# Reordered start-up of the cross-attention and FFN kernel: split key-weight load, earlier first transpose, new PSUM bank order, and moved work in the first pipeline steps

A Trainium2 kernel in raw Bass, reviewed for correctness before it was run.

## The reference

~~~python
import numpy as np
import jax
import jax.numpy as jnp
def _softmax(x, axis=-1):
    return jax.nn.softmax(x, axis=axis)
def _gelu(x):
    return jax.nn.gelu(x, approximate=True)
def _silu(x):
    return jax.nn.silu(x)
def _sigmoid(x):
    return jax.nn.sigmoid(x)
def _layernorm(x, axis=-1, eps=1e-05):
    m = jnp.mean(x, axis=axis, keepdims=True)
    v = jnp.var(x, axis=axis, keepdims=True)
    return (x - m) / jnp.sqrt(v + eps)
def _scatter_add(tgt, idx, src, axis=0):
    return tgt.at[idx].add(src)
def _segment_sum(src, seg, n):
    return jax.ops.segment_sum(src, seg, n)
kernel_name = 'mk_xattn_ffn_d1_seqx_r4_242909'
def setup_inputs(seed: int=0):
    np.random.seed(seed)
    _w = jnp.asarray
    def _rec_inputs():
        import jax
        import jax.numpy as jnp
        _rk = jax.random.key(seed)
        x = 7.22e-05 + 1 * jax.random.normal(jax.random.fold_in(_rk, 1), (4, 1024, 256), jnp.float32)
        _lenS = 1024 - jax.random.randint(jax.random.fold_in(_rk, 7), (4,), 0, max(1, 1024 // 4) + 1, jnp.int32)
        _lenS2 = 77 - jax.random.randint(jax.random.fold_in(_rk, 8), (4,), 0, max(1, 77 // 4) + 1, jnp.int32)
        _ctx_1024P = jax.random.normal(jax.random.fold_in(_rk, 11), (4, 16, 256), jnp.float32)
        _ctx_1024c = jax.random.dirichlet(jax.random.fold_in(_rk, 511), 0.3 * jnp.ones((16,), jnp.float32), (4, 77))
        _ctx_1024t = jnp.einsum('bsk,bkd->bsd', _ctx_1024c, _ctx_1024P)
        _ctx_1024t = _ctx_1024t * jax.lax.rsqrt(jnp.mean(jnp.square(_ctx_1024t)) + 1e-12) * 0.953939
        ctx_1024 = 4.13588e-05 + 0.999923 * (_ctx_1024t + 0.3 * jax.random.normal(jax.random.fold_in(_rk, 611), (4, 77, 256), jnp.float32))
        fside_1x16xSxS2_0 = 8.74812e-05 + 1.00005 * jax.random.normal(jax.random.fold_in(_rk, 12), (1, 16, 1024, 77), jnp.float32)
        _validS = jnp.arange(1024)[None, :] < _lenS[:, None]
        _validS2 = jnp.arange(77)[None, :] < _lenS2[:, None]
        _causal = jnp.tril(jnp.ones((1024, 1024), dtype=bool))
        mask_Bx1x1xS2_ff0 = jnp.where(jnp.ones((4, 1, 1, 77), dtype=bool), 0.0, -1000000000.0).astype(jnp.float32)
        return (x, ctx_1024, fside_1x16xSxS2_0, mask_Bx1x1xS2_ff0)
    x, ctx_1024, fside_1x16xSxS2_0, mask_Bx1x1xS2_ff0 = _rec_inputs()
    def _L0_xattn_setup():
        import jax, jax.numpy as jnp
        import numpy as np
        HIDDEN = 256
        NUM_HEADS = 16
        HEAD_DIM = 64
        key = jax.random.key(seed)
        ks = jax.random.split(key, 8)
        B, Sq, Skv = (4, 512, 512)
        scale = 1.0 / np.sqrt(HIDDEN)
        inp = {'q_hidden_states': jax.random.normal(ks[0], (B, Sq, HIDDEN), jnp.float32), 'kv_hidden_states': jax.random.normal(ks[1], (B, Skv, HIDDEN), jnp.float32), 'attention_bias': jax.random.normal(ks[2], (1, NUM_HEADS, Sq, Skv), jnp.float32), 'attention_mask': jnp.zeros((B, 1, 1, Skv), jnp.float32), 'Wq': jax.random.normal(ks[3], (HIDDEN, NUM_HEADS * HEAD_DIM), jnp.float32) * scale, 'Wk': jax.random.normal(ks[4], (HIDDEN, NUM_HEADS * HEAD_DIM), jnp.float32) * scale, 'Wv': jax.random.normal(ks[5], (HIDDEN, NUM_HEADS * HEAD_DIM), jnp.float32) * scale, 'Wo': jax.random.normal(ks[6], (NUM_HEADS * HEAD_DIM, HIDDEN), jnp.float32) * scale}
        return inp
    _L0_xattn_all = _L0_xattn_setup()
    _L0_xattn_in = {k: v for k, v in _L0_xattn_all.items() if k in ('Wq', 'Wk', 'Wv', 'Wo')}
    del _L0_xattn_all
    def _L0_ffn_setup():
        import jax, jax.numpy as jnp
        import numpy as np
        import math
        BETA = 0.9
        THRESHOLD = 1.0
        NUM_STEPS = 5
        ALPHA = 2.0
        @jax.custom_vjp
        def spike_fn(u):
            return (u > 0).astype(u.dtype)
        def _spike_fwd(u):
            return (spike_fn(u), u)
        def _spike_bwd(u, g):
            s = jnp.pi / 2.0 * ALPHA * u
            return (g * (ALPHA / 2.0) / (1.0 + s * s),)
        spike_fn.defvjp(_spike_fwd, _spike_bwd)
        key = jax.random.key(seed)
        k1, k2, k3 = jax.random.split(key, 3)
        n_embd = 256
        x = jax.random.normal(k1, (4, 512, n_embd), dtype=jnp.float32)
        W_fc = jax.random.normal(k2, (4 * n_embd, n_embd), dtype=jnp.float32) / math.sqrt(n_embd)
        W_proj = jax.random.normal(k3, (n_embd, 4 * n_embd), dtype=jnp.float32) / math.sqrt(4 * n_embd)
        return {'x': x, 'W_fc': W_fc, 'W_proj': W_proj}
    _L0_ffn_all = _L0_ffn_setup()
    _L0_ffn_in = {k: v for k, v in _L0_ffn_all.items() if k in ('W_fc', 'W_proj')}
    del _L0_ffn_all
    return {'x': x, 'ctx_1024': ctx_1024, 'fside_1x16xSxS2_0': fside_1x16xSxS2_0, 'mask_Bx1x1xS2_ff0': mask_Bx1x1xS2_ff0, 'L0_xattn_Wq': _L0_xattn_in['Wq'], 'L0_xattn_Wk': _L0_xattn_in['Wk'], 'L0_xattn_Wv': _L0_xattn_in['Wv'], 'L0_xattn_Wo': _L0_xattn_in['Wo'], 'L0_ffn_W_fc': _L0_ffn_in['W_fc'], 'L0_ffn_W_proj': _L0_ffn_in['W_proj']}
def reference(x, ctx_1024, fside_1x16xSxS2_0, mask_Bx1x1xS2_ff0, L0_xattn_Wq, L0_xattn_Wk, L0_xattn_Wv, L0_xattn_Wo, L0_ffn_W_fc, L0_ffn_W_proj):
    import jax
    import jax.numpy as jnp
    def _L0_xattn_ref(q_hidden_states, kv_hidden_states, attention_bias, attention_mask, Wq, Wk, Wv, Wo):
        import jax, jax.numpy as jnp
        import numpy as np
        HIDDEN = 256
        NUM_HEADS = 16
        HEAD_DIM = 64
        B, Sq, D = q_hidden_states.shape
        Skv = kv_hidden_states.shape[1]
        H, Dh = (NUM_HEADS, HEAD_DIM)
        q = (q_hidden_states @ Wq).reshape(B, Sq, H, Dh)
        k = (kv_hidden_states @ Wk).reshape(B, Skv, H, Dh)
        v = (kv_hidden_states @ Wv).reshape(B, Skv, H, Dh)
        bias = attention_bias + attention_mask
        scores = jnp.einsum('bqhd,bkhd->bhqk', q, k) + bias
        probs = jax.nn.softmax(scores, axis=-1)
        attn = jnp.einsum('bhqk,bkhd->bqhd', probs, v)
        attn = attn.reshape(B, Sq, H * Dh)
        return attn @ Wo
    def _L0_ffn_ref(x, W_fc, W_proj):
        import jax, jax.numpy as jnp
        import numpy as np
        import math
        BETA = 0.9
        THRESHOLD = 1.0
        NUM_STEPS = 5
        ALPHA = 2.0
        @jax.custom_vjp
        def spike_fn(u):
            return (u > 0).astype(u.dtype)
        def _spike_fwd(u):
            return (spike_fn(u), u)
        def _spike_bwd(u, g):
            s = jnp.pi / 2.0 * ALPHA * u
            return (g * (ALPHA / 2.0) / (1.0 + s * s),)
        spike_fn.defvjp(_spike_fwd, _spike_bwd)
        h = jnp.square(jax.nn.relu(jnp.einsum('bsd,fd->bsf', x, W_fc)))
        y = jnp.einsum('bsf,df->bsd', h, W_proj)
        def step(mem, _):
            reset = jax.lax.stop_gradient(spike_fn(mem - THRESHOLD))
            mem_new = BETA * mem + y - reset * THRESHOLD
            spk = spike_fn(mem_new - THRESHOLD)
            return (mem_new, spk)
        mem0 = jnp.zeros_like(y)
        _, spks = jax.lax.scan(step, mem0, None, length=NUM_STEPS)
        return jnp.sum(spks, axis=0) / NUM_STEPS
    x = x + _L0_xattn_ref(_layernorm(x, axis=-1), ctx_1024, fside_1x16xSxS2_0, mask_Bx1x1xS2_ff0, L0_xattn_Wq, L0_xattn_Wk, L0_xattn_Wv, L0_xattn_Wo)
    x = x + _L0_ffn_ref(_layernorm(x, axis=-1), L0_ffn_W_fc, L0_ffn_W_proj)
    return x
_drawn_inputs = setup_inputs
def setup_inputs(seed=0):
    import zlib
    import numpy as np
    out = dict(_drawn_inputs(seed))
    spreads = {}
    factors = {}
    for name, (base, spread) in spreads.items():
        noise = np.random.default_rng([zlib.crc32(name.encode()), seed]).standard_normal(out[name].shape)
        drawn = base * np.exp(spread * noise) if base else spread * noise
        out[name] = jnp.asarray(drawn.astype(out[name].dtype))
    for name, factor in factors.items():
        out[name] = (out[name] * factor).astype(out[name].dtype)
    return out
~~~

## The kernel before

This version passed the check below.

Parts that the change does not touch are left out, as marked.

~~~python
from contextlib import ExitStack
import numpy as np
import concourse.bass as bass
from concourse import mybir
ALU = mybir.AluOpType
ACT = mybir.ActivationFunctionType
F32 = mybir.dt.float32
F32R = mybir.dt.float32r
AX_X = mybir.AxisListType.X
P = 128
B, SEQ, D = 4, 1024, 256
H, DH, KV = 16, 64, 77
F = 1024
HK = H * KV
DC = D // P
FC = F // P
PAIRS = B // 2 * SEQ // P
HALF = PAIRS // 2
HP = H * DH // P
CHUNKS = -(-HK // P)
LAST = HK - (CHUNKS - 1) * P
BANK = 512
EPS = 1e-5
BETA, THRESHOLD, NUM_STEPS = 0.9, 1.0, 5
SCORE_COLS = [(c, min(c + BANK, HK)) for c in range(0, HK, BANK)]
CHUNK_GROUPS = [range(c, min(c + 4, CHUNKS)) for c in range(0, CHUNKS, 4)]
PER_BANK = BANK // (2 * KV)
HEAD_GROUPS = [range(i, min(i + PER_BANK, HP)) for i in range(0, HP, PER_BANK)]
FOLD_STEPS = [(c, r, heads) for c in range(DC) for r in range(2) for heads in HEAD_GROUPS]
FOLDS, PER_CHUNK = len(FOLD_STEPS), len(FOLD_STEPS) // DC
PASSES = [(0, 0), (0, 1), (1, 0)]
def spike_count(y):
    one, beta = np.float32(THRESHOLD), np.float32(BETA)
    mem, count = np.float32(0), 0
    for _ in range(NUM_STEPS):
        reset = np.float32(mem - one > 0)
        mem = beta * mem + y - reset * one
        count += int(mem - one > 0)
    return count
def spike_thresholds():
    found = []
    for count in range(1, NUM_STEPS + 1):
        below, above = (int(np.float32(v).view(np.int32)) for v in (0.125, 2.0))
        while above - below > 1:
            middle = (below + above) // 2
            if spike_count(np.int32(middle).view(np.float32)) >= count:
                above = middle
            else:
                below = middle
        found.append(float(np.int32(below).view(np.float32)))
    return found
def build(nc, x, ctxT, bias, mask, wqT, wk, wv, wo, wfcT, wpT, out):
    theta = spike_thresholds()
    with ExitStack() as ctx:
        def sb(name, shape, dt=F32):
            return ctx.enter_context(nc.sbuf_tensor(name, shape, dt))
        def psum(name, cols):
            return ctx.enter_context(nc.psum_tensor(name, [P, cols], F32))
        def sem(name):
            return ctx.enter_context(nc.semaphore(name))
# ... lines 61 to 85 left out
        with ExitStack() as early:
            def tmp(name, shape):
                return early.enter_context(nc.sbuf_tensor(name, shape, F32))
            wkv_sb = tmp("wkv_sb", [P, 2, DC, H * DH])
            ctxT_sb = tmp("ctxT_sb", [P, DC, B * KV])
            kT0 = tmp("kT0", [P, HP, 2 * KV])
            vT0 = tmp("vT0", [P, HP, 2 * KV])
            wfc_raw = tmp("wfc_raw", [P, DC, F])
            wp_raw = tmp("wp_raw", [P, FC, D])
        pT_hl = sb("pT_hl", [P, 2, CHUNKS * P], F32R)
        hT_hl = sb("hT_hl", [P, 2, FC, 2 * P], F32R)
        x2T_hl = sb("x2T_hl", [P, 2, DC, 2 * P], F32R)
        relu_sb = sb("relu_sb", [P, 2, BANK])
        x_res = sb("x_res", [P, 2, D])
        x1 = sb("x1", [P, 2, D])
        x1_old = sb("x1_old", [P, 2, D])
        spikes = sb("spikes", [P, 2, D])
        kT, vT = [kT0, kT1], [vT0, vT1]
        vw_stage = wkv_sb[:, :, :, :].rearrange("p w c n -> p (w c n)")[:, 0:2 * HK]
        ps_fold = psum("ps_fold", 4 * BANK)
        ps_s, ps_x = ps_fold[:, 0:3 * BANK], ps_fold[:, 3 * BANK:4 * BANK]
        ps_t = [psum("ps_t0", BANK), psum("ps_t1", BANK)]
        ps_o = psum("ps_o", BANK)
        ps_y = psum("ps_y", BANK)
        v_banks = [ps_t[0][:, :], ps_t[1][:, :], ps_o[:, :], ps_y[:, :]]
        k_banks = [ps_s[:, 0:BANK], ps_s[:, BANK:2 * BANK], ps_s[:, 2 * BANK:3 * BANK], ps_x[:, :]] + v_banks
        ctx_loaded, wk_loaded, wv_loaded = sem("ctx_loaded"), sem("wk_loaded"), sem("wv_loaded")
        wqT_loaded, wo_loaded, mask_loaded = sem("wqT_loaded"), sem("wo_loaded"), sem("mask_loaded")
        wfc_loaded, wp_loaded = sem("wfc_loaded"), sem("wp_loaded")
        blank_ready, ident_ready, power_ready = sem("blank_ready"), sem("ident_ready"), sem("power_ready")
        kv_psum = sem("kv_psum")
        kv_even = sem("kv_even")
        kv_odd = sem("kv_odd")
        fold_psum = sem("fold_psum")
        a_hi_done = sem("a_hi_done")
        fold_read = sem("fold_read")
        vw_psum = sem("vw_psum")
        vw_hi_done = sem("vw_hi_done")
        vw_split = sem("vw_split")
        w_hi_done = sem("w_hi_done")
        w_split = sem("w_split")
        x_loaded, bias_loaded, res_loaded = sem("x_loaded"), sem("bias_loaded"), sem("res_loaded")
        out_stored = sem("out_stored")
        ln_step = [sem("ln_step_x"), sem("ln_step_x1")]
# ... lines 130 to 133 left out
        xT_psum, x2T_psum = sem("xT_psum"), sem("x2T_psum")
        xT_hi, x2T_hi = sem("xT_hi"), sem("x2T_hi")
        xT_split, x2T_split = sem("xT_split"), sem("x2T_split")
        scores_psum = sem("scores_psum")
        masked = sem("masked")
# ... lines 139 to 159 left out
        block = ctx.enter_context(nc.Block())
        def wait(eng, s, value):
            if not isinstance(value, int) or value > 0:
                eng.wait_ge(s, value)
        def f32(ap):
            return ap.bitcast(F32)
        def fold_bank(n):
            return ps_fold[:, n % 4 * BANK:n % 4 * BANK + BANK]
        def in_bank(n):
            heads = FOLD_STEPS[n][2]
            return fold_bank(n)[:, 0:len(heads) * 2 * KV].rearrange("p (i b k) -> p b i k", b=2, k=KV)
        def in_heads(ap, n):
            _, r, heads = FOLD_STEPS[n]
            return ap.rearrange("p b (i r k) -> p r b i k", r=2, k=KV)[:, r, :, heads.start:heads.stop, :]
        def chunks(bank, group):
            return bank[:, 0:len(group) * P].rearrange("p (n q) -> p n q", q=P)
        def per_head(ap):
            return ap.rearrange("p (h k) -> p h k", k=KV)
        def stages(j):
            if not isinstance(j, int):
                return True, True, True, True
            return j < PAIRS, 0 <= j - 1 < PAIRS, 0 <= j - 2 < PAIRS, 0 <= j - 3 < PAIRS
        @block.sync
        def _(sp):
            sp.dma_start(ctxT_sb[:, :, :], ctxT.rearrange("(c p) n -> p c n", p=P)).then_inc(ctx_loaded, 16)
            sp.dma_start(wkv_sb[:, 0, :, :], wk.rearrange("(c p) n -> p c n", p=P)).then_inc(wk_loaded, 16)
            sp.dma_start(wqT_sb[:, :, :], wqT.rearrange("(c p) n -> p c n", p=P)).then_inc(wqT_loaded, 16)
            sp.dma_start(x_in[:, :, :], x[0]).then_inc(x_loaded, 16)
            sp.dma_start(mask_sb[:, :, :], mask.partition_broadcast(P)).then_inc(mask_loaded, 16)
            sp.dma_start(bias_sb[:, :], bias[0]).then_inc(bias_loaded, 16)
            sp.dma_start(wkv_sb[:, 1, :, :], wv.rearrange("(c p) n -> p c n", p=P)).then_inc(wv_loaded, 16)
            sp.dma_start(wo_sb[:, :, :], wo.rearrange("(c p) n -> p c n", p=P)).then_inc(wo_loaded, 16)
            sp.dma_start(wfc_raw[:, :, :], wfcT.rearrange("(c p) n -> p c n", p=P)).then_inc(wfc_loaded, 16)
            sp.dma_start(wp_raw[:, :, :], wpT.rearrange("(c p) n -> p c n", p=P)).then_inc(wp_loaded, 16)
            def load_bias(j, q):
                wait(sp, masked, 2 * j)
                sp.dma_start(bias_sb[:, :], bias[q]).then_inc(bias_loaded, 16)
            def load_x(j):
                wait(sp, xn_ready, j)
                sp.dma_start(x_in[:, :, :], x[j]).then_inc(x_loaded, 16)
            def load_residual(p):
                wait(sp, x1_ready, 2 * p)
                if isinstance(p, int) and p == 0:
                    sp.wait_ge(w_split, 2)
                sp.dma_start(x_res[:, :, :], x[p]).then_inc(res_loaded, 16)
            def store(k):
                sp.wait_ge(out_ready, k + 1)
                sp.dma_start(out[k], spikes[:, :, :]).then_inc(out_stored, 16)
            def step(j, q):
                score, value, _, spike = stages(j)
                if score:
                    load_bias(j, q)
                if value:
                    load_residual(j - 1)
                if not isinstance(j, int) or j + 1 < PAIRS:
                    load_x(j + 1)
                if spike:
# ... lines 217 to 220 left out
            step(3, 3)
            with sp.Fori(4, HALF) as j:
                step(j, j)
            step(HALF, 0)
            with sp.Fori(HALF + 1, PAIRS - 1) as j:
                step(j, j - HALF)
            step(PAIRS - 1, HALF - 1)
            step(PAIRS, None)
            step(PAIRS + 1, None)
            step(PAIRS + 2, None)
            sp.wait_ge(out_stored, 16 * PAIRS)
        @block.tensor
        def _(pe):
            def product(dst, lhs, rhs, first, last):
                for n, (i, k) in enumerate(PASSES):
                    ins = nc.tensor.matmul(dst, lhs(i), rhs(k), start=first and n == 0,
                                           stop=last and n == len(PASSES) - 1)
                return ins
            def key_values(w, banks, first):
                for n in range(HP):
                    if n >= len(banks):
                        before = first + n - len(banks)
                        pe.wait_ge(kv_odd if before % 2 else kv_even, before // 2 + 1)
                    for c in range(DC):
                        ins = nc.tensor.matmul(banks[n % len(banks)][:, 0:B * KV], wkv_sb[:, w, c, n * P:n * P + P],
                                               ctxT_sb[:, c, :], start=c == 0, stop=c == DC - 1)
                    ins.then_inc(kv_psum, 1)
            def fold_product(done, n, left, right):
                c, r, heads = FOLD_STEPS[n]
                wait(pe, fold_read, done + n - 3)
                rows = slice(r * DH, r * DH + DH)
                for i, pair in enumerate(heads):
                    ins = nc.tensor.matmul(fold_bank(n)[:, i * 2 * KV:(i + 1) * 2 * KV],
                                           left[rows, pair, c * P:c * P + P], right[rows, pair, :],
                                           start=True, stop=True)
                ins.then_inc(fold_psum, 1)
            def fold_a(s):
                if s == 0:
                    pe.wait_ge(wqT_loaded, 16)
                    pe.wait_ge(kv_even, HP // 2)
                    pe.wait_ge(kv_odd, HP // 2)
                else:
                    pe.wait_ge(biased, 2 * HALF)
                    pe.wait_ge(xT_split, HALF + 1)
                for n in range(FOLDS):
                    fold_product(2 * s * FOLDS, n, wqT_sb, kT[s])
                pe.wait_ge(fold_read, (2 * s + 1) * FOLDS)
            def turn_vw(s, dc):
                pe.wait_ge(fold_read, (2 * s + 1) * FOLDS + (dc + 1) * PER_CHUNK)
                for b in range(2):
                    for g, group in enumerate(CHUNK_GROUPS):
# ... lines 272 to 278 left out
                        ins.then_inc(vw_psum, 1)
            def fold_vw(s):
                if s == 0:
                    pe.wait_ge(wo_loaded, 16)
                    pe.wait_ge(kv_even, HP)
                    pe.wait_ge(kv_odd, HP)
                    pe.wait_ge(biased, 2)
                    pe.wait_ge(xT_split, 2)
                else:
                    pe.wait_ge(biased, 2 * HALF + 2)
                    pe.wait_ge(xT_split, HALF + 2)
                for n in range(PER_CHUNK + 4):
                    fold_product((2 * s + 1) * FOLDS, n, wo_sb, vT[s])
# ... lines 292 to 299 left out
                if s == 1:
                    pe.wait_ge(vw_split, 8 * len(CHUNK_GROUPS))
            def turn_x(dst_ready):
                for c in range(DC):
# ... lines 304 to 306 left out
                ins.then_inc(dst_ready, 1)
            def turn_x_in(j):
                pe.wait_ge(xn_ready, j + 1)
                if isinstance(j, int) and j == 0:
                    pe.wait_ge(ident_ready, 1)
                if not isinstance(j, int) or j >= 3:
                    pe.wait_ge(x2T_split, j - 2)
                elif j:
                    pe.wait_ge(xT_split, j)
                turn_x(xT_psum)
            def turn_x1(m):
                pe.wait_ge(x2n_ready, m + 1)
                if isinstance(m, int):
                    pe.wait_ge(xT_split, min(m + 3, PAIRS))
                else:
                    pe.wait_ge(xT_split, m + 3)
                turn_x(x2T_psum)
            def scores(j, t, n):
                if n == 0:
                    pe.wait_ge(xT_split, j + 1)
                    wait(pe, biased, 2 * j + t)
                lo, hi = SCORE_COLS[n]
# ... lines 329 to 350 left out
            def ffn_up(m, u, bank):
                if u == 0:
                    pe.wait_ge(x2T_split, m + 1)
                    if isinstance(m, int) and m == 0:
                        pe.wait_ge(w_split, 2)
                for f in (2 * u, 2 * u + 1):
                    for c in range(DC):
                        ins = product(ps_t[bank][:, f % 2 * 2 * P:f % 2 * 2 * P + 2 * P],
                                      lambda i: wfc_hl[:, i, c, f * P:f * P + P],
                                      lambda k: x2T_hl[:, k, c, :], c == 0, c == DC - 1)
                ins.then_inc(h_psum, 1)
            def ffn_down(m):
                wait(pe, out_ready, m)
                for t in range(2):
                    for f in range(FC):
                        if t == 0 and f % 2 == 0:
                            pe.wait_ge(h_split, 4 * m + f // 2 + 1)
                        ins = product(ps_y[:, t * D:t * D + D], lambda i: hT_hl[:, i, f, t * P:t * P + P],
                                      lambda k: wp_hl[:, k, f, :], f == 0, f == FC - 1)
                ins.then_inc(y_psum, 1)
            def step(j):
                score, value, ffn, _ = stages(j)
                p, m = j - 1, j - 2
                if ffn:
                    turn_x1(m)
                if value:
                    if isinstance(j, int) and p == 0:
                        pe.wait_ge(vw_split, 4 * len(CHUNK_GROUPS))
                    if not isinstance(j, int) or m > 0:
                        wait(pe, relu_done, 4 * m)
                    wait(pe, pT_split, 6 * p)
                    turn_probs(p, 0, 0, 0)
                    turn_probs(p, 0, 1, 1)
                if score:
                    scores(j, 0, 0)
                if value:
                    pe.wait_ge(pT_split, 6 * p + 1)
                    turn_probs(p, 0, 2, 0)
                if score:
                    scores(j, 0, 1)
                    scores(j, 0, 2)
                if ffn:
                    if value:
                        pe.wait_ge(pT_split, 6 * p + 2)
                    else:
                        pe.wait_ge(relu_done, 4 * m)
                    ffn_up(m, 0, 1)
                if value:
                    values(p, 0)
                if ffn:
                    if value:
                        pe.wait_ge(pT_split, 6 * p + 3)
                    ffn_up(m, 1, 0)
                if value:
                    if ffn:
                        pe.wait_ge(relu_done, 4 * m + 1)
                    turn_probs(p, 1, 0, 1)
                if score:
                    scores(j, 1, 0)
                if value:
                    if ffn:
                        pe.wait_ge(relu_done, 4 * m + 2)
                    turn_probs(p, 1, 1, 0)
                if score:
                    scores(j, 1, 1)
                if value:
                    pe.wait_ge(pT_split, 6 * p + 4)
                    turn_probs(p, 1, 2, 1)
                if score:
                    scores(j, 1, 2)
                if ffn:
# ... lines 422 to 425 left out
                    ffn_up(m, 2, 0)
                if not isinstance(j, int) or j + 1 < PAIRS:
                    turn_x_in(j + 1)
                if ffn:
                    if value:
                        pe.wait_ge(pT_split, 6 * p + 6)
                    else:
                        pe.wait_ge(relu_done, 4 * m + 1)
                    ffn_up(m, 3, 1)
                if value:
                    values(p, 1)
                if ffn:
                    ffn_down(m)
            def loops():
                step(1)
                step(2)
                step(3)
                with pe.Fori(4, HALF) as j:
                    step(j)
                fold_a(1)
                step(HALF)
                fold_vw(1)
                with pe.Fori(HALF + 1, PAIRS - 1) as j:
                    step(j)
                step(PAIRS - 1)
                step(PAIRS)
                step(PAIRS + 1)
            pe.wait_ge(ctx_loaded, 16)
            pe.wait_ge(wk_loaded, 16)
            key_values(0, k_banks, 0)
            fold_a(0)
            turn_x_in(0)
            step(0)
            pe.wait_ge(wv_loaded, 16)
            key_values(1, v_banks, HP)
            fold_vw(0)
            loops()
        @block.scalar
        def _(act):
            def copy(dst, src):
                return nc.scalar.activation(dst, src, ACT.Copy)
            def fold_a(s):
                if s == 1:
                    act.wait_ge(scores_psum, 2 * HALF)
                for n, (c, _, _) in enumerate(FOLD_STEPS):
                    act.wait_ge(fold_psum, 2 * s * FOLDS + n + 1)
                    copy(in_heads(a_hl[:, 0, :, c, :], n), in_bank(n)).then_inc(a_hi_done, 1)
            def fold_vw(s):
                if s == 0:
                    act.wait_ge(kv_psum, 2 * HP)
                else:
                    act.wait_ge(attn_psum, 2 * HALF)
                for dc in range(DC):
# ... lines 479 to 482 left out
                    for b in range(2):
                        for g, group in enumerate(CHUNK_GROUPS):
                            act.wait_ge(vw_psum, len(CHUNK_GROUPS) * ((2 * s + dc) * 2 + b) + g + 1)
                            copy(vw_hl[:, 0, b, group.start:group.stop, dc * P:dc * P + P],
                                 chunks(v_banks[g], group)).then_inc(vw_hi_done, 1)
            def turn_hi(dst, wait_psum, count, done):
                act.wait_ge(wait_psum, count)
                copy(dst, ps_x[:, :].rearrange("p (c q) -> p c q", c=DC)).then_inc(done, 1)
            def x_hi(j):
                wait(act, scores_psum, 2 * j)
                turn_hi(xT_hl[:, 0, :, :], xT_psum, j + 1, xT_hi)
            def x1_hi(m):
                wait(act, h_psum, 4 * m)
                turn_hi(x2T_hl[:, 0, :, :], x2T_psum, m + 1, x2T_hi)
            def probs_hi(p, t, g, bank):
                n = 6 * p + 3 * t + g
                if g == 0:
                    wait(act, attn_psum, 2 * p + t)
                act.wait_ge(pT_psum, n + 1)
                w = len(CHUNK_GROUPS[g]) * P
                copy(pT_hl[:, 0, g * BANK:g * BANK + w], ps_t[bank][:, 0:w]).then_inc(pT_hi, 1)
            def keep_x1(m):
                act.wait_ge(x1_ready, 2 * m + 2)
                wait(act, out_ready, m)
                copy(x1_old[:, :, :], x1[:, :, :]).then_inc(x1_copied, 1)
            def exponent(j, t):
                act.wait_ge(shifted, 2 * j + t + 1)
                nc.scalar.activation(s_ab[t][:, :], s_ab[t][:, :], ACT.Exp).then_inc(exp_done, 1)
# ... lines 511 to 514 left out
                nc.scalar.activation(relu_sb[:, u % 2, :], ps_t[bank][:, :], ACT.Relu).then_inc(relu_done, 1)
            def hidden_hi(m, u):
                act.wait_ge(relu_done, 4 * m + u + 1)
                r = relu_sb[:, u % 2, :]
                nc.scalar.activation(r, r, ACT.Square).then_inc(squared, 1)
                wait(act, y_psum, m)
                act.wait_ge(squared, 4 * m + u + 1)
                copy(hT_hl[:, 0, 2 * u:2 * u + 2, :],
                     relu_sb[:, u % 2, :].rearrange("p (f q) -> p f q", f=2)).then_inc(h_hi, 1)
            def step(j):
                score, value, ffn, _ = stages(j)
                p, m = j - 1, j - 2
                if ffn:
                    x1_hi(m)
                if value:
                    probs_hi(p, 0, 0, 0)
                    probs_hi(p, 0, 1, 1)
                    probs_hi(p, 0, 2, 0)
                if ffn:
                    relu(m, 0, 1)
                    hidden_hi(m, 0)
                    relu(m, 1, 0)
                    hidden_hi(m, 1)
                    keep_x1(m)
                if value:
                    probs_hi(p, 1, 0, 1)
                    probs_hi(p, 1, 1, 0)
                    probs_hi(p, 1, 2, 1)
                if score:
                    exponent(j, 0)
                if ffn:
                    relu(m, 2, 0)
                    hidden_hi(m, 2)
                if not isinstance(j, int) or j + 1 < PAIRS:
                    x_hi(j + 1)
                if ffn:
                    relu(m, 3, 1)
                    hidden_hi(m, 3)
                if score:
                    exponent(j, 1)
            def keys_values(out, banks, first):
                for n in range(1, HP, 2):
                    act.wait_ge(kv_psum, first + n + 1)
                    for s in range(2):
                        ins = copy(out[s][:, n, :], banks[n % len(banks)][:, s * 2 * KV:(s + 1) * 2 * KV])
                    ins.then_inc(kv_odd, 1)
            keys_values(kT, k_banks, 0)
            fold_a(0)
            x_hi(0)
            x_hi(1)
            keys_values(vT, v_banks, HP)
            exponent(0, 0)
            exponent(0, 1)
            act.wait_ge(wfc_loaded, 16)
            copy(wfc_hl[:, 0, :, :], wfc_raw[:, :, :]).then_inc(w_hi_done, 1)
            act.wait_ge(wp_loaded, 16)
            copy(wp_hl[:, 0, :, :], wp_raw[:, :, :]).then_inc(w_hi_done, 1)
            fold_vw(0)
            act.wait_ge(w_split, 2)
            step(1)
            step(2)
            step(3)
            with act.Fori(4, HALF) as j:
                step(j)
            fold_a(1)
            step(HALF)
            fold_vw(1)
            with act.Fori(HALF + 1, PAIRS - 1) as j:
                step(j)
            step(PAIRS - 1)
            step(PAIRS)
            step(PAIRS + 1)
        @block.vector
        def _(dve):
            def subtract(dst, a, b):
                return nc.vector.tensor_tensor(dst, a, b, ALU.subtract)
            def fold_a(s):
                for n, (c, _, _) in enumerate(FOLD_STEPS):
                    dve.wait_ge(a_hi_done, s * FOLDS + n + 1)
                    subtract(in_heads(a_hl[:, 1, :, c, :], n), in_bank(n),
                             f32(in_heads(a_hl[:, 0, :, c, :], n))).then_inc(fold_read, 1)
            def fold_vw(s):
                for dc in range(DC):
                    for b in range(2):
                        for g, group in enumerate(CHUNK_GROUPS):
                            dve.wait_ge(vw_hi_done, len(CHUNK_GROUPS) * ((2 * s + dc) * 2 + b) + g + 1)
                            at = (b, slice(group.start, group.stop), slice(dc * P, dc * P + P))
                            subtract(vw_hl[:, 1, *at], chunks(v_banks[g], group), f32(vw_hl[:, 0, *at]))\
                                .then_inc(vw_split, 1)
            def turn_lo(hl, hi_done, count, done):
                dve.wait_ge(hi_done, count)
                subtract(hl[:, 1, :, :], ps_x[:, :].rearrange("p (c q) -> p c q", c=DC),
# ... lines 607 to 616 left out
            def layer_apply(which, src, j, done):
# ... lines 618 to 622 left out
                ins.then_inc(done, 1)
            def x_stats(j):
                dve.wait_ge(x_loaded, 16 * (j + 1))
                layer_stats(0, x_in, j)
            def x_apply(j):
                if not isinstance(j, int) or j >= 3:
                    dve.wait_ge(x2T_psum, j - 2)
# ... lines 630 to 649 left out
            def sums(j, t):
# ... lines 651 to 654 left out
                nc.vector.reciprocal(head_inv[:, t, :], head_sum[:, t, :]).then_inc(inv_ready, 1)
            def probs_lo(p, t, g, bank):
                dve.wait_ge(pT_hi, 6 * p + 3 * t + g + 1)
                w = len(CHUNK_GROUPS[g]) * P
# ... lines 659 to 680 left out
                                                   op0=ALU.is_gt, op1=ALU.add).then_inc(spike_step, 1)
            def add_spikes(k):
                flat = spikes[:, :, :].rearrange("p t d -> p (t d)")
                dve.wait_ge(spike_step, NUM_STEPS * (k + 1))
                dve.wait_ge(x1_copied, k + 1)
                nc.vector.scalar_tensor_tensor(out=flat, in0=flat, scalar=1.0 / NUM_STEPS,
                                               in1=x1_old[:, :, :].rearrange("p t d -> p (t d)"),
                                               op0=ALU.mult, op1=ALU.add).then_inc(out_ready, 1)
            def step(j):
                score, value, ffn, spike = stages(j)
                p, m, k = j - 1, j - 2, j - 3
                more = not isinstance(j, int) or j + 1 < PAIRS
                if ffn:
                    turn_lo(x2T_hl, x2T_hi, m + 1, x2T_split)
                if value:
                    probs_lo(p, 0, 0, 0)
                    probs_lo(p, 0, 1, 1)
                if more:
                    x_stats(j + 1)
                if value:
                    probs_lo(p, 0, 2, 0)
                if spike:
                    count_spikes(k, 0, 2)
                if score:
                    add_bias(j, 0)
                if spike:
                    count_spikes(k, 3, NUM_STEPS - 1)
                    add_spikes(k)
                if more:
                    x_apply(j + 1)
                if ffn:
                    hidden_lo(m, 0)
                    hidden_lo(m, 1)
                if value:
                    probs_lo(p, 1, 0, 1)
                    residual(p, 0)
                    probs_lo(p, 1, 1, 0)
                    probs_lo(p, 1, 2, 1)
                if score:
                    sums(j, 0)
                    add_bias(j, 1)
                if ffn:
                    hidden_lo(m, 2)
                if more:
                    turn_lo(xT_hl, xT_hi, j + 2, xT_split)
                if ffn:
                    hidden_lo(m, 3)
                if value:
                    residual(p, 1)
                    x1_stats(p)
                if score:
                    sums(j, 1)
                if value:
                    x1_apply(p)
            def keys_values(out, banks, first):
                for n in range(0, HP, 2):
                    dve.wait_ge(kv_psum, first + n + 1)
                    for s in range(2):
                        ins = nc.vector.tensor_copy(out[s][:, n, :],
                                                    banks[n % len(banks)][:, s * 2 * KV:(s + 1) * 2 * KV])
                    ins.then_inc(kv_even, 1)
            keys_values(kT, k_banks, 0)
            x_stats(0)
            x_apply(0)
            fold_a(0)
            turn_lo(xT_hl, xT_hi, 1, xT_split)
            x_stats(1)
            add_bias(0, 0)
            x_apply(1)
            add_bias(0, 1)
            turn_lo(xT_hl, xT_hi, 2, xT_split)
            keys_values(vT, v_banks, HP)
            sums(0, 0)
            sums(0, 1)
            fold_vw(0)
            dve.wait_ge(w_split, 2)
            step(1)
            step(2)
            step(3)
            with dve.Fori(4, HALF) as j:
                step(j)
            fold_a(1)
            step(HALF)
            fold_vw(1)
            with dve.Fori(HALF + 1, PAIRS - 1) as j:
                step(j)
            step(PAIRS - 1)
# ... lines 768 to 771 left out
        def _(pool):
            def spread(stat):
                return stat.unsqueeze(2).broadcast_to([P, H, KV])
            def add_mask(j, t, s):
                if t == 0:
                    pool.wait_ge(bias_loaded, 16 * (j + 1))
                    if isinstance(j, int) and j == 0:
                        pool.wait_ge(mask_loaded, 16)
                if not isinstance(j, int) or j > 0:
                    pool.wait_ge(pT_psum, 6 * (j - 1) + 3 * t + 3)
                row = mask_sb[:, 2 * s + t, :].unsqueeze(1).broadcast_to([P, H, KV])
                nc.gpsimd.tensor_tensor(per_head(s_ab[t][:, :]), per_head(bias_sb[:, :]), row, ALU.add)\
                    .then_inc(masked, 1)
            def shift(j, t):
                pool.wait_ge(max_ready, 2 * j + t + 1)
                s = per_head(s_ab[t][:, :])
                nc.gpsimd.tensor_tensor(s, s, spread(head_max[:, t, :]), ALU.subtract).then_inc(shifted, 1)
            def normalise(j, t):
                pool.wait_ge(inv_ready, 2 * j + t + 1)
                s = per_head(s_ab[t][:, :])
# ... lines 792 to 799 left out
            def step(j, half):
                score, value, _, _ = stages(j)
                p = j - 1
                if value:
                    normalise(p, 1)
                if score:
                    add_mask(j, 0, half)
                if not isinstance(j, int) or j + 1 < PAIRS:
                    layer_scale(0, j + 1)
                if score:
                    shift(j, 0)
                    add_mask(j, 1, half)
                    normalise(j, 0)
                    shift(j, 1)
                if value:
                    layer_scale(1, p)
            nc.gpsimd.memset(ident[:, :], 0.0).then_inc(blank_ready, 1)
            nc.gpsimd.memset(half_power[:, :], -0.5).then_inc(power_ready, 1)
            nc.gpsimd.memset(eps_sb[:, :], EPS).then_inc(power_ready, 1)
            pool.wait_ge(blank_ready, 1)
            nc.gpsimd.affine_select(out=ident[:, :], in_=ident[:, :], compare_op=ALU.not_equal, fill=1.0,
                                    base=0, pattern=[[-1, P]], channel_multiplier=1).then_inc(ident_ready, 1)
            pool.wait_ge(power_ready, 2)
            layer_scale(0, 0)
            add_mask(0, 0, 0)
            add_mask(0, 1, 0)
            layer_scale(0, 1)
            shift(0, 0)
            shift(0, 1)
            normalise(0, 0)
            for n, (raw, hl) in enumerate(((wfc_raw, wfc_hl), (wp_raw, wp_hl))):
                pool.wait_ge(w_hi_done, n + 1)
                nc.gpsimd.tensor_tensor(hl[:, 1, :, :], raw[:, :, :], f32(hl[:, 0, :, :]), ALU.subtract)\
                    .then_inc(w_split, 1)
            pool.wait_ge(w_split, 2)
            step(1, 0)
            step(2, 0)
            step(3, 0)
            with pool.Fori(4, HALF) as j:
                step(j, 0)
            step(HALF, 1)
            with pool.Fori(HALF + 1, PAIRS - 1) as j:
                step(j, 1)
            step(PAIRS - 1, 1)
            step(PAIRS, None)
            step(PAIRS + 1, None)
def kernel(x, ctx_1024, fside_1x16xSxS2_0, mask_Bx1x1xS2_ff0, L0_xattn_Wq, L0_xattn_Wk, L0_xattn_Wv,
# ... lines 847 to 851 left out
    def pairs(a):
        return a.reshape(2, 2, SEQ // P, P, D).transpose(0, 2, 3, 1, 4).reshape(PAIRS, P, 2, D)
    host = {
        "x": pairs(_np.asarray(x)),
# ... lines 856 to 858 left out
        "wqT": _np.asarray(L0_xattn_Wq).T,
        "wk": _np.asarray(L0_xattn_Wk),
        "wv": _np.asarray(L0_xattn_Wv),
        "wo": _np.asarray(L0_xattn_Wo),
# ... lines 863 to 867 left out
    for name, a in host.items():
        arrays[f"in_{name}"] = _np.ascontiguousarray(a)
        args[name] = nc.dram_tensor(f"in_{name}", a.shape, _mybir.dt.from_np(a.dtype), kind="ExternalInput").ap()
    args["out"] = nc.dram_tensor("out_0", (PAIRS, P, 2, D), F32, kind="ExternalOutput").ap()
# ... lines 872 to 876 left out
~~~

## The change

The change shortens the time before the main loop. It loads `x[0]` first, brings in `wk` in two column halves so that key products can start on the first half, and runs the first layernorm and transpose ahead of the key products, with `ps_x` now the last key bank. It also interleaves the value products with the two score tiles of trip 0, spreads the weight splits and exponentials over the engines' idle time, and delays the first FFN transpose inside step 2. In every step it also issues one probability copy before `keep_x1` and moves `residual(p, 0)` one place later.

~~~diff
--- before.py
+++ after.py
@@ -26,8 +26,9 @@
 CHUNK_GROUPS = [range(c, min(c + 4, CHUNKS)) for c in range(0, CHUNKS, 4)]
 PER_BANK = BANK // (2 * KV)
 HEAD_GROUPS = [range(i, min(i + PER_BANK, HP)) for i in range(0, HP, PER_BANK)]
 FOLD_STEPS = [(c, r, heads) for c in range(DC) for r in range(2) for heads in HEAD_GROUPS]
+WK_HALVES = [slice(0, HP // 2 * P), slice(HP // 2 * P, HP * P)]
 FOLDS, PER_CHUNK = len(FOLD_STEPS), len(FOLD_STEPS) // DC
 PASSES = [(0, 0), (0, 1), (1, 0)]
 def spike_count(y):
     one, beta = np.float32(THRESHOLD), np.float32(BETA)
@@ -107,9 +108,9 @@
         ps_t = [psum("ps_t0", BANK), psum("ps_t1", BANK)]
         ps_o = psum("ps_o", BANK)
         ps_y = psum("ps_y", BANK)
         v_banks = [ps_t[0][:, :], ps_t[1][:, :], ps_o[:, :], ps_y[:, :]]
-        k_banks = [ps_s[:, 0:BANK], ps_s[:, BANK:2 * BANK], ps_s[:, 2 * BANK:3 * BANK], ps_x[:, :]] + v_banks
+        k_banks = [ps_s[:, 0:BANK], ps_s[:, BANK:2 * BANK], ps_s[:, 2 * BANK:3 * BANK]] + v_banks + [ps_x[:, :]]
         ctx_loaded, wk_loaded, wv_loaded = sem("ctx_loaded"), sem("wk_loaded"), sem("wv_loaded")
         wqT_loaded, wo_loaded, mask_loaded = sem("wqT_loaded"), sem("wo_loaded"), sem("mask_loaded")
         wfc_loaded, wp_loaded = sem("wfc_loaded"), sem("wp_loaded")
         blank_ready, ident_ready, power_ready = sem("blank_ready"), sem("ident_ready"), sem("power_ready")
@@ -178,14 +179,18 @@
         def stages(j):
             if not isinstance(j, int):
                 return True, True, True, True
             return j < PAIRS, 0 <= j - 1 < PAIRS, 0 <= j - 2 < PAIRS, 0 <= j - 3 < PAIRS
+        def waits_for_x1(j):
+            return isinstance(j, int) and j == 2
         @block.sync
         def _(sp):
+            sp.dma_start(x_in[:, :, :], x[0]).then_inc(x_loaded, 16)
             sp.dma_start(ctxT_sb[:, :, :], ctxT.rearrange("(c p) n -> p c n", p=P)).then_inc(ctx_loaded, 16)
-            sp.dma_start(wkv_sb[:, 0, :, :], wk.rearrange("(c p) n -> p c n", p=P)).then_inc(wk_loaded, 16)
+            for cols in WK_HALVES:
+                sp.dma_start(wkv_sb[:, 0, :, cols], wk[:, cols].rearrange("(c p) n -> p c n", p=P))\
+                    .then_inc(wk_loaded, 16)
             sp.dma_start(wqT_sb[:, :, :], wqT.rearrange("(c p) n -> p c n", p=P)).then_inc(wqT_loaded, 16)
-            sp.dma_start(x_in[:, :, :], x[0]).then_inc(x_loaded, 16)
             sp.dma_start(mask_sb[:, :, :], mask.partition_broadcast(P)).then_inc(mask_loaded, 16)
             sp.dma_start(bias_sb[:, :], bias[0]).then_inc(bias_loaded, 16)
             sp.dma_start(wkv_sb[:, 1, :, :], wv.rearrange("(c p) n -> p c n", p=P)).then_inc(wv_loaded, 16)
             sp.dma_start(wo_sb[:, :, :], wo.rearrange("(c p) n -> p c n", p=P)).then_inc(wo_loaded, 16)
@@ -237,11 +242,15 @@
                                            stop=last and n == len(PASSES) - 1)
                 return ins
             def key_values(w, banks, first):
                 for n in range(HP):
+                    if w == 0 and n in (0, HP // 2):
+                        pe.wait_ge(wk_loaded, 32 if n else 16)
                     if n >= len(banks):
                         before = first + n - len(banks)
                         pe.wait_ge(kv_odd if before % 2 else kv_even, before // 2 + 1)
+                    elif w == 0 and n == HP - 1:
+                        pe.wait_ge(xT_split, 1)
                     for c in range(DC):
                         ins = nc.tensor.matmul(banks[n % len(banks)][:, 0:B * KV], wkv_sb[:, w, c, n * P:n * P + P],
                                                ctxT_sb[:, c, :], start=c == 0, stop=c == DC - 1)
                     ins.then_inc(kv_psum, 1)
@@ -370,9 +379,9 @@
                 ins.then_inc(y_psum, 1)
             def step(j):
                 score, value, ffn, _ = stages(j)
                 p, m = j - 1, j - 2
-                if ffn:
+                if ffn and not waits_for_x1(j):
                     turn_x1(m)
                 if value:
                     if isinstance(j, int) and p == 0:
                         pe.wait_ge(vw_split, 4 * len(CHUNK_GROUPS))
@@ -389,8 +398,10 @@
                 if score:
                     scores(j, 0, 1)
                     scores(j, 0, 2)
                 if ffn:
+                    if waits_for_x1(j):
+                        turn_x1(m)
                     if value:
                         pe.wait_ge(pT_split, 6 * p + 2)
                     else:
                         pe.wait_ge(relu_done, 4 * m)
@@ -449,16 +460,19 @@
                     step(j)
                 step(PAIRS - 1)
                 step(PAIRS)
                 step(PAIRS + 1)
+            turn_x_in(0)
             pe.wait_ge(ctx_loaded, 16)
-            pe.wait_ge(wk_loaded, 16)
             key_values(0, k_banks, 0)
             fold_a(0)
-            turn_x_in(0)
-            step(0)
+            for n in range(len(SCORE_COLS)):
+                scores(0, 0, n)
             pe.wait_ge(wv_loaded, 16)
             key_values(1, v_banks, HP)
+            turn_x_in(1)
+            for n in range(len(SCORE_COLS)):
+                scores(0, 1, n)
             fold_vw(0)
             loops()
         @block.scalar
         def _(act):
@@ -523,22 +537,26 @@
                      relu_sb[:, u % 2, :].rearrange("p (f q) -> p f q", f=2)).then_inc(h_hi, 1)
             def step(j):
                 score, value, ffn, _ = stages(j)
                 p, m = j - 1, j - 2
-                if ffn:
+                if ffn and not waits_for_x1(j):
                     x1_hi(m)
                 if value:
                     probs_hi(p, 0, 0, 0)
                     probs_hi(p, 0, 1, 1)
                     probs_hi(p, 0, 2, 0)
                 if ffn:
+                    if waits_for_x1(j):
+                        x1_hi(m)
                     relu(m, 0, 1)
                     hidden_hi(m, 0)
                     relu(m, 1, 0)
                     hidden_hi(m, 1)
+                if value:
+                    probs_hi(p, 1, 0, 1)
+                if ffn:
                     keep_x1(m)
                 if value:
-                    probs_hi(p, 1, 0, 1)
                     probs_hi(p, 1, 1, 0)
                     probs_hi(p, 1, 2, 1)
                 if score:
                     exponent(j, 0)
@@ -557,20 +575,20 @@
                     act.wait_ge(kv_psum, first + n + 1)
                     for s in range(2):
                         ins = copy(out[s][:, n, :], banks[n % len(banks)][:, s * 2 * KV:(s + 1) * 2 * KV])
                     ins.then_inc(kv_odd, 1)
+            x_hi(0)
             keys_values(kT, k_banks, 0)
             fold_a(0)
-            x_hi(0)
-            x_hi(1)
             keys_values(vT, v_banks, HP)
-            exponent(0, 0)
-            exponent(0, 1)
             act.wait_ge(wfc_loaded, 16)
             copy(wfc_hl[:, 0, :, :], wfc_raw[:, :, :]).then_inc(w_hi_done, 1)
+            x_hi(1)
+            exponent(0, 0)
             act.wait_ge(wp_loaded, 16)
             copy(wp_hl[:, 0, :, :], wp_raw[:, :, :]).then_inc(w_hi_done, 1)
             fold_vw(0)
+            exponent(0, 1)
             act.wait_ge(w_split, 2)
             step(1)
             step(2)
             step(3)
@@ -689,9 +707,9 @@
             def step(j):
                 score, value, ffn, spike = stages(j)
                 p, m, k = j - 1, j - 2, j - 3
                 more = not isinstance(j, int) or j + 1 < PAIRS
-                if ffn:
+                if ffn and not waits_for_x1(j):
                     turn_lo(x2T_hl, x2T_hi, m + 1, x2T_split)
                 if value:
                     probs_lo(p, 0, 0, 0)
                     probs_lo(p, 0, 1, 1)
@@ -705,17 +723,19 @@
                     add_bias(j, 0)
                 if spike:
                     count_spikes(k, 3, NUM_STEPS - 1)
                     add_spikes(k)
+                if waits_for_x1(j):
+                    turn_lo(x2T_hl, x2T_hi, m + 1, x2T_split)
                 if more:
                     x_apply(j + 1)
                 if ffn:
                     hidden_lo(m, 0)
                     hidden_lo(m, 1)
                 if value:
                     probs_lo(p, 1, 0, 1)
+                    probs_lo(p, 1, 1, 0)
                     residual(p, 0)
-                    probs_lo(p, 1, 1, 0)
                     probs_lo(p, 1, 2, 1)
                 if score:
                     sums(j, 0)
                     add_bias(j, 1)
@@ -738,22 +758,22 @@
                     for s in range(2):
                         ins = nc.vector.tensor_copy(out[s][:, n, :],
                                                     banks[n % len(banks)][:, s * 2 * KV:(s + 1) * 2 * KV])
                     ins.then_inc(kv_even, 1)
-            keys_values(kT, k_banks, 0)
             x_stats(0)
             x_apply(0)
+            turn_lo(xT_hl, xT_hi, 1, xT_split)
+            keys_values(kT, k_banks, 0)
+            x_stats(1)
+            x_apply(1)
             fold_a(0)
-            turn_lo(xT_hl, xT_hi, 1, xT_split)
-            x_stats(1)
             add_bias(0, 0)
-            x_apply(1)
+            keys_values(vT, v_banks, HP)
             add_bias(0, 1)
             turn_lo(xT_hl, xT_hi, 2, xT_split)
-            keys_values(vT, v_banks, HP)
             sums(0, 0)
+            fold_vw(0)
             sums(0, 1)
-            fold_vw(0)
             dve.wait_ge(w_split, 2)
             step(1)
             step(2)
             step(3)
@@ -825,13 +845,13 @@
             add_mask(0, 1, 0)
             layer_scale(0, 1)
             shift(0, 0)
             shift(0, 1)
-            normalise(0, 0)
             for n, (raw, hl) in enumerate(((wfc_raw, wfc_hl), (wp_raw, wp_hl))):
                 pool.wait_ge(w_hi_done, n + 1)
                 nc.gpsimd.tensor_tensor(hl[:, 1, :, :], raw[:, :, :], f32(hl[:, 0, :, :]), ALU.subtract)\
                     .then_inc(w_split, 1)
+            normalise(0, 0)
             pool.wait_ge(w_split, 2)
             step(1, 0)
             step(2, 0)
             step(3, 0)
~~~

## The check

The check is the build for the chip, then a run in the instruction-level simulator with its race detector on. The run must end, and the outputs must be finite and agree with the reference within bounds. The ways it can end:

A. it passes
B. a data race: two accesses to the same memory (SBUF, PSUM or DRAM) that nothing orders, a PSUM bank conflict among them
C. a semaphore race: a wait that different increments can meet, or an increment or clear that is not ordered with a wait and can change what the wait sees
D. deadlock or hang: instructions wait on each other for ever, whether the build finds the cycle, the simulator stops, or the run times out
E. NaN or inf turns up in an output or on the way
F. wrong values: finite, but they differ from the reference by more than the check allows
G. a read of memory that was never written or still holds another tile's data, or an access out of bounds
H. the build refuses the kernel: no space, an operand or instruction that the hardware rules do not allow, or a check of the builder such as low-precision accumulation
I. the chip stops the program with an error

## The review, before the run

**Split `wk` load (least trusted).** The sync engine now issues two DMAs back to back, one per entry of `WK_HALVES`. Both end in `.then_inc(wk_loaded, 16)`, and nothing stands between them.
- The tensor engine waits `pe.wait_ge(wk_loaded, 32 if n else 16)`. At n = 0 it takes 16 to mean that columns 0..511 have landed.
- The Trainium skill's page on DMA says one DMA's +16 is the sum of up to 16 engines finishing separately. It also says DMAs from one issuing engine do not complete in FIFO order, and that two in-flight DMAs must not share a semaphore with an intermediate wait.
- For example, 10 increments from the first half and 6 from the second give 16 while part of the first half is missing. The wait can therefore be met by different sets of increments.
- The wait for 32 is sound, because only both full counts reach it.
- The old code had one increment of 16 on `wk_loaded`. The other start-up loads have their own semaphores. Repeated loads are serialised: `load_x` waits for `xn_ready`, and `load_bias` waits for `masked`. This is the first semaphore with two DMAs in flight and a wait between their totals.
- The slices themselves are right: 512 columns each, and n = 0..3 read only the first half.

**`ps_x`.** `turn_x_in(0)` writes it, ACT then DVE read it, and key product n = 7 rewrites it behind `pe.wait_ge(xT_split, 1)`. ACT reads key 7, and `fold_a(0)` waits for `kv_odd` 4 before fold step 3 reuses the bank. `turn_x_in(1)` follows `fold_read >= 12`. `fold_vw(0)` waits for `xT_split` 2. Safe.

**`ps_t`, `ps_o`, `ps_y`.** Keys 3..6 use them. `fold_a(0)` waits for `kv_even` 4 and `kv_odd` 4 before the value products write them. Value products n >= 4 wait for counts 5 and up. Safe.

**Scores of trip 0.** `scores(0, 1, 0)` waits for `biased` 1. `x_hi(1)` waits for `scores_psum` 2 before overwriting `xT_hl`, so moving `turn_x_in(1)` ahead of the second score tile does not clobber the operand. Safe.

**`xn`.** `x_apply(1)` comes after `turn_lo(xT_hl, xT_hi, 1, xT_split)`, which implies that PE has read the old data. In step 2, `x_apply(3)` waits for `x2T_psum` 1 and follows the moved `turn_lo`. Safe.

**Start-up deadlock.**
- DVE `x_stats(1)` needs `load_x(1)`, which needs only `xn_ready` 1.
- `x_apply(1)` needs Pool's `layer_scale(0, 1)`, which follows two masks that wait only for loads.
- ACT `exponent(0, 0)` needs `shifted` 1, and Pool gives that before its weight splits.
- `w_hi_done` 2 then releases Pool, and `normalise(0, 0)` needs `sums(0, 0)`, which precedes DVE's `fold_vw(0)`.
- `sums(0, 1)` needs `exponent(0, 1)`, which follows ACT's `fold_vw(0)`. No cycle.

**Step 2.** PE, ACT and DVE all move the x1 transpose under the same `waits_for_x1(j)`. PE does it after `scores(2, 0, 2)`. DVE takes it after `add_bias(2, 0)`, which those scores feed. `ffn_up` still waits for `x2T_split`. No cycle.

**`keep_x1` and `residual`.** `probs_hi(p, 1, 0, 1)` needs `attn_psum` 2p+1 and `turn_probs`, and neither needs `x1_copied`. DVE's `probs_lo(p, 1, 1, 0)` needs ACT past `keep_x1(m)`, which needs only the previous `residual` and `add_spikes`. Safe on every trip, tail included.

**Aliased early buffers.** The late tiles stay behind `w_split` 2, `vw_split` 12 and `kv_psum` 16. The moved `normalise(0, 0)` touches only `s_ab[0]` and `head_inv`. Safe.

**Numerics.** The arithmetic is the same as before. If the DMAs happen to land in order, the values are right, so the likely report is the semaphore race and not wrong output.

Chances: A 28%, B 7%, C 58%, D 3%, E 1%, F 1%, G 1%, H 1%, I 0%.

Forecast: C

## The result

The version failed with a semaphore race.

~~~text
SemaphoreRace: PE (I-206) waits for semaphore $101 wk_loaded >= 16, which can be met by SP (I-54) (incremented it to 16) and also by SP (I-55) (incremented it to 32): on hardware the wait may pass after either.
~~~

## The repair

A later version passed the same check. Against the failing version:

~~~diff
--- before.py
+++ after.py
@@ -104,19 +104,20 @@
         kT, vT = [kT0, kT1], [vT0, vT1]
         vw_stage = wkv_sb[:, :, :, :].rearrange("p w c n -> p (w c n)")[:, 0:2 * HK]
         ps_fold = psum("ps_fold", 4 * BANK)
         ps_s, ps_x = ps_fold[:, 0:3 * BANK], ps_fold[:, 3 * BANK:4 * BANK]
         ps_t = [psum("ps_t0", BANK), psum("ps_t1", BANK)]
         ps_o = psum("ps_o", BANK)
         ps_y = psum("ps_y", BANK)
         v_banks = [ps_t[0][:, :], ps_t[1][:, :], ps_o[:, :], ps_y[:, :]]
         k_banks = [ps_s[:, 0:BANK], ps_s[:, BANK:2 * BANK], ps_s[:, 2 * BANK:3 * BANK]] + v_banks + [ps_x[:, :]]
-        ctx_loaded, wk_loaded, wv_loaded = sem("ctx_loaded"), sem("wk_loaded"), sem("wv_loaded")
+        ctx_loaded, wv_loaded = sem("ctx_loaded"), sem("wv_loaded")
+        wk_loaded = [sem("wk_loaded_0"), sem("wk_loaded_1")]
         wqT_loaded, wo_loaded, mask_loaded = sem("wqT_loaded"), sem("wo_loaded"), sem("mask_loaded")
         wfc_loaded, wp_loaded = sem("wfc_loaded"), sem("wp_loaded")
         blank_ready, ident_ready, power_ready = sem("blank_ready"), sem("ident_ready"), sem("power_ready")
         kv_psum = sem("kv_psum")
         kv_even = sem("kv_even")
         kv_odd = sem("kv_odd")
         fold_psum = sem("fold_psum")
         a_hi_done = sem("a_hi_done")
         fold_read = sem("fold_read")
@@ -180,21 +181,21 @@
             if not isinstance(j, int):
                 return True, True, True, True
             return j < PAIRS, 0 <= j - 1 < PAIRS, 0 <= j - 2 < PAIRS, 0 <= j - 3 < PAIRS
         def waits_for_x1(j):
             return isinstance(j, int) and j == 2
         @block.sync
         def _(sp):
             sp.dma_start(x_in[:, :, :], x[0]).then_inc(x_loaded, 16)
             sp.dma_start(ctxT_sb[:, :, :], ctxT.rearrange("(c p) n -> p c n", p=P)).then_inc(ctx_loaded, 16)
-            for cols in WK_HALVES:
+            for loaded, cols in zip(wk_loaded, WK_HALVES):
                 sp.dma_start(wkv_sb[:, 0, :, cols], wk[:, cols].rearrange("(c p) n -> p c n", p=P))\
-                    .then_inc(wk_loaded, 16)
+                    .then_inc(loaded, 16)
             sp.dma_start(wqT_sb[:, :, :], wqT.rearrange("(c p) n -> p c n", p=P)).then_inc(wqT_loaded, 16)
             sp.dma_start(mask_sb[:, :, :], mask.partition_broadcast(P)).then_inc(mask_loaded, 16)
             sp.dma_start(bias_sb[:, :], bias[0]).then_inc(bias_loaded, 16)
             sp.dma_start(wkv_sb[:, 1, :, :], wv.rearrange("(c p) n -> p c n", p=P)).then_inc(wv_loaded, 16)
             sp.dma_start(wo_sb[:, :, :], wo.rearrange("(c p) n -> p c n", p=P)).then_inc(wo_loaded, 16)
             sp.dma_start(wfc_raw[:, :, :], wfcT.rearrange("(c p) n -> p c n", p=P)).then_inc(wfc_loaded, 16)
             sp.dma_start(wp_raw[:, :, :], wpT.rearrange("(c p) n -> p c n", p=P)).then_inc(wp_loaded, 16)
             def load_bias(j, q):
                 wait(sp, masked, 2 * j)
@@ -238,19 +239,19 @@
         def _(pe):
             def product(dst, lhs, rhs, first, last):
                 for n, (i, k) in enumerate(PASSES):
                     ins = nc.tensor.matmul(dst, lhs(i), rhs(k), start=first and n == 0,
                                            stop=last and n == len(PASSES) - 1)
                 return ins
             def key_values(w, banks, first):
                 for n in range(HP):
                     if w == 0 and n in (0, HP // 2):
-                        pe.wait_ge(wk_loaded, 32 if n else 16)
+                        pe.wait_ge(wk_loaded[n // (HP // 2)], 16)
                     if n >= len(banks):
                         before = first + n - len(banks)
                         pe.wait_ge(kv_odd if before % 2 else kv_even, before // 2 + 1)
                     elif w == 0 and n == HP - 1:
                         pe.wait_ge(xT_split, 1)
                     for c in range(DC):
                         ins = nc.tensor.matmul(banks[n % len(banks)][:, 0:B * KV], wkv_sb[:, w, c, n * P:n * P + P],
                                                ctxT_sb[:, c, :], start=c == 0, stop=c == DC - 1)
                     ins.then_inc(kv_psum, 1)
~~~

## Why

**The lines.** The sync engine loads `wk` in two pieces:
`for cols in WK_HALVES:` with both transfers ending in `.then_inc(wk_loaded, 16)`.
Nothing stands between the two `sp.dma_start` calls, so both can be in flight together. Their increments all go to the one semaphore `wk_loaded`.

The tensor engine waits with
`pe.wait_ge(wk_loaded, 32 if n else 16)`.
`HP` is 16 * 64 // 128 = 8, so this runs at n = 0 (for 16) and at n = 4 (for 32).

**The arithmetic.** The wait at n = 0 is meant to say that columns 0..511 have landed. A count of 16 does not say which transfer supplied it. `wk_loaded` ends at 32, and only the full 32 implies both transfers. At 16 the count may come from the first half alone or from a mixture of both halves, because the Trainium skill's page on DMA says the 16 is made up of separate +1 writes by engines that finish independently. The products at n = 0..3 could then read part of `wkv_sb[:, 0, :, 0:512]` before it is filled.

The tool reports exactly this wait: `wk_loaded >= 16` "can be met by SP (I-54) (incremented it to 16) and also by SP (I-55) (incremented it to 32)". Those two fit the two passes of the `WK_HALVES` loop, the only increments of this semaphore in the printed code. In the version before the change, one transfer gave the one increment and the wait for 16 was its total, so the question did not arise.

The wait for 32 at n = 4 is sound as a count, since only both full increments reach it. The message does not name it.

**The repair.** Three edits work together:
- `wk_loaded = [sem("wk_loaded_0"), sem("wk_loaded_1")]` gives each half its own semaphore.
- `for loaded, cols in zip(wk_loaded, WK_HALVES):` with `.then_inc(loaded, 16)` ties each transfer to its own one.
- `pe.wait_ge(wk_loaded[n // (HP // 2)], 16)` picks index 0 at n = 0 and index 1 at n = 4.

Each wait now asks for the total of a semaphore that one transfer increments, so no other transfer can meet it. This is a cure and not a silencing: the half that the products read is the half that the wait names. The early start on the first half is kept. The change to the second wait is needed as well, because neither new semaphore ever reaches 32.

Removing `wk_loaded` from the line that declares `ctx_loaded` and `wv_loaded` only makes room for the list. The repair leaves the rest of the change alone: the order of `k_banks`, the early `turn_x_in(0)`, `waits_for_x1`, the moved `normalise(0, 0)`, `residual` and `keep_x1`. The repaired version passed with all of these in place, so none of them fails this check.

**Not settled.** The message is about the semaphore, and no output of the failing version is shown. Whether the simulated run would have given right values, or whether a data race on `wkv_sb` would also have been reported, is not run.

## On a chip

Yes, it could: the first key products could read columns of `wk` that have not landed, giving wrong keys with no error raised. The Trainium skill's page on DMA supports this: it describes stale partitions on trn2 when two DMAs in flight shared a semaphore, gone once each had its own. How often it would strike this kernel is not shown.

## The review in hindsight

The review found the fault, gave the right letter and ranked it first. The deciding step was to ask what the intermediate value 16 stands for: both DMAs "end in `.then_inc(wk_loaded, 16)`, and nothing stands between them". It then set that against the wait for 16 at n = 0. Its split of 10 increments and 6 shows why a reached count is no proof of the first half. It also kept the sound wait for 32 apart from the unsound wait for 16, and it predicted a semaphore race and not wrong output.

One claim goes further than its support. The review calls this "the first semaphore with two DMAs in flight and a wait between their totals", but among the semaphores that repeated DMAs increment it argues the point only for `x_loaded` and `bias_loaded`. `res_loaded` and `out_stored` are also incremented by repeated DMAs and are not discussed. The repaired version passes without touching them, so the forecast did not suffer.

## What to carry to other kernels

When one load is split so that work can start on the first piece, look at the semaphore: if both pieces increment it and both can be in flight, a wait for the first piece's share does not identify that piece. While both can be in flight, a count below the total of all increments issued by then does not say which bytes have landed. Give each piece its own semaphore and wait for that semaphore's full count. Issue order on one engine is no substitute, because completion is not FIFO per issuing engine.
